# Whole-half diagonal tiles, new homes for the dense rows, and a reordered opening of id spreads and table look-ups with new PSUM banks

A Trainium2 kernel in raw Bass, reviewed for correctness before it was run.

## The reference

~~~python
import numpy as np
import jax
import jax.numpy as jnp
def _softmax(x, axis=-1):
    return jax.nn.softmax(x, axis=axis)
def _gelu(x):
    return jax.nn.gelu(x, approximate=True)
def _silu(x):
    return jax.nn.silu(x)
def _sigmoid(x):
    return jax.nn.sigmoid(x)
def _layernorm(x, axis=-1, eps=1e-05):
    m = jnp.mean(x, axis=axis, keepdims=True)
    v = jnp.var(x, axis=axis, keepdims=True)
    return (x - m) / jnp.sqrt(v + eps)
def _scatter_add(tgt, idx, src, axis=0):
    return tgt.at[idx].add(src)
def _segment_sum(src, seg, n):
    return jax.ops.segment_sum(src, seg, n)
kernel_name = 'mk_dlrm_tower_d1_rec_r8_35020c'
def setup_inputs(seed: int=0):
    np.random.seed(seed)
    _w = jnp.asarray
    def _rec_inputs():
        import jax
        import jax.numpy as jnp
        _tk = jax.random.key(seed)
        dense_ctx = jax.random.normal(jax.random.fold_in(_tk, 190), (512, 16), jnp.float32)
        ids = jnp.stack([jax.random.randint(jax.random.fold_in(_tk, 200 + f), (512,), 0, v, jnp.int32) for f, v in enumerate([12500, 125000, 1000, 12500, 12500, 125000, 1000, 1250, 125000, 1000, 1250, 125000, 12500, 125000, 12500, 1000, 1250, 125000, 1000, 12500, 1250, 12500, 1250, 1000, 1000, 1000, 12500, 1000, 12500, 12500, 1000, 1000, 12500, 1250, 1250, 12500, 12500, 1000, 12500])], axis=1)
        tbl_0 = 0.05 * jax.random.normal(jax.random.fold_in(_tk, 500 + 0), (12500, 32), jnp.float32)
        tbl_1 = 0.05 * jax.random.normal(jax.random.fold_in(_tk, 500 + 1), (125000, 32), jnp.float32)
        tbl_2 = 0.05 * jax.random.normal(jax.random.fold_in(_tk, 500 + 2), (1000, 32), jnp.float32)
        tbl_3 = 0.05 * jax.random.normal(jax.random.fold_in(_tk, 500 + 3), (12500, 32), jnp.float32)
        tbl_4 = 0.05 * jax.random.normal(jax.random.fold_in(_tk, 500 + 4), (12500, 32), jnp.float32)
        tbl_5 = 0.05 * jax.random.normal(jax.random.fold_in(_tk, 500 + 5), (125000, 32), jnp.float32)
        tbl_6 = 0.05 * jax.random.normal(jax.random.fold_in(_tk, 500 + 6), (1000, 32), jnp.float32)
        tbl_7 = 0.05 * jax.random.normal(jax.random.fold_in(_tk, 500 + 7), (1250, 32), jnp.float32)
        tbl_8 = 0.05 * jax.random.normal(jax.random.fold_in(_tk, 500 + 8), (125000, 32), jnp.float32)
        tbl_9 = 0.05 * jax.random.normal(jax.random.fold_in(_tk, 500 + 9), (1000, 32), jnp.float32)
        tbl_10 = 0.05 * jax.random.normal(jax.random.fold_in(_tk, 500 + 10), (1250, 32), jnp.float32)
        tbl_11 = 0.05 * jax.random.normal(jax.random.fold_in(_tk, 500 + 11), (125000, 32), jnp.float32)
        tbl_12 = 0.05 * jax.random.normal(jax.random.fold_in(_tk, 500 + 12), (12500, 32), jnp.float32)
        tbl_13 = 0.05 * jax.random.normal(jax.random.fold_in(_tk, 500 + 13), (125000, 32), jnp.float32)
        tbl_14 = 0.05 * jax.random.normal(jax.random.fold_in(_tk, 500 + 14), (12500, 32), jnp.float32)
        tbl_15 = 0.05 * jax.random.normal(jax.random.fold_in(_tk, 500 + 15), (1000, 32), jnp.float32)
        tbl_16 = 0.05 * jax.random.normal(jax.random.fold_in(_tk, 500 + 16), (1250, 32), jnp.float32)
        tbl_17 = 0.05 * jax.random.normal(jax.random.fold_in(_tk, 500 + 17), (125000, 32), jnp.float32)
        tbl_18 = 0.05 * jax.random.normal(jax.random.fold_in(_tk, 500 + 18), (1000, 32), jnp.float32)
        tbl_19 = 0.05 * jax.random.normal(jax.random.fold_in(_tk, 500 + 19), (12500, 32), jnp.float32)
        tbl_20 = 0.05 * jax.random.normal(jax.random.fold_in(_tk, 500 + 20), (1250, 32), jnp.float32)
        tbl_21 = 0.05 * jax.random.normal(jax.random.fold_in(_tk, 500 + 21), (12500, 32), jnp.float32)
        tbl_22 = 0.05 * jax.random.normal(jax.random.fold_in(_tk, 500 + 22), (1250, 32), jnp.float32)
        tbl_23 = 0.05 * jax.random.normal(jax.random.fold_in(_tk, 500 + 23), (1000, 32), jnp.float32)
        tbl_24 = 0.05 * jax.random.normal(jax.random.fold_in(_tk, 500 + 24), (1000, 32), jnp.float32)
        tbl_25 = 0.05 * jax.random.normal(jax.random.fold_in(_tk, 500 + 25), (1000, 32), jnp.float32)
        tbl_26 = 0.05 * jax.random.normal(jax.random.fold_in(_tk, 500 + 26), (12500, 32), jnp.float32)
        tbl_27 = 0.05 * jax.random.normal(jax.random.fold_in(_tk, 500 + 27), (1000, 32), jnp.float32)
        tbl_28 = 0.05 * jax.random.normal(jax.random.fold_in(_tk, 500 + 28), (12500, 32), jnp.float32)
        tbl_29 = 0.05 * jax.random.normal(jax.random.fold_in(_tk, 500 + 29), (12500, 32), jnp.float32)
        tbl_30 = 0.05 * jax.random.normal(jax.random.fold_in(_tk, 500 + 30), (1000, 32), jnp.float32)
        tbl_31 = 0.05 * jax.random.normal(jax.random.fold_in(_tk, 500 + 31), (1000, 32), jnp.float32)
        tbl_32 = 0.05 * jax.random.normal(jax.random.fold_in(_tk, 500 + 32), (12500, 32), jnp.float32)
        tbl_33 = 0.05 * jax.random.normal(jax.random.fold_in(_tk, 500 + 33), (1250, 32), jnp.float32)
        tbl_34 = 0.05 * jax.random.normal(jax.random.fold_in(_tk, 500 + 34), (1250, 32), jnp.float32)
        tbl_35 = 0.05 * jax.random.normal(jax.random.fold_in(_tk, 500 + 35), (12500, 32), jnp.float32)
        tbl_36 = 0.05 * jax.random.normal(jax.random.fold_in(_tk, 500 + 36), (12500, 32), jnp.float32)
        tbl_37 = 0.05 * jax.random.normal(jax.random.fold_in(_tk, 500 + 37), (1000, 32), jnp.float32)
        tbl_38 = 0.05 * jax.random.normal(jax.random.fold_in(_tk, 500 + 38), (12500, 32), jnp.float32)
        _rk = jax.random.fold_in(_tk, 7)
        W_top1 = 0.0363456 * jax.random.normal(jax.random.fold_in(_tk, 801), (757, 512), jnp.float32)
        W_top2 = 0.0441942 * jax.random.normal(jax.random.fold_in(_tk, 802), (512, 256), jnp.float32)
        W_top3 = 0.0625 * jax.random.normal(jax.random.fold_in(_tk, 803), (256, 1), jnp.float32)
        b_top1 = jnp.zeros((512,), jnp.float32)
        b_top2 = jnp.zeros((256,), jnp.float32)
        return (dense_ctx, ids, tbl_0, tbl_1, tbl_2, tbl_3, tbl_4, tbl_5, tbl_6, tbl_7, tbl_8, tbl_9, tbl_10, tbl_11, tbl_12, tbl_13, tbl_14, tbl_15, tbl_16, tbl_17, tbl_18, tbl_19, tbl_20, tbl_21, tbl_22, tbl_23, tbl_24, tbl_25, tbl_26, tbl_27, tbl_28, tbl_29, tbl_30, tbl_31, tbl_32, tbl_33, tbl_34, tbl_35, tbl_36, tbl_37, tbl_38, W_top1, b_top1, W_top2, b_top2, W_top3)
    dense_ctx, ids, tbl_0, tbl_1, tbl_2, tbl_3, tbl_4, tbl_5, tbl_6, tbl_7, tbl_8, tbl_9, tbl_10, tbl_11, tbl_12, tbl_13, tbl_14, tbl_15, tbl_16, tbl_17, tbl_18, tbl_19, tbl_20, tbl_21, tbl_22, tbl_23, tbl_24, tbl_25, tbl_26, tbl_27, tbl_28, tbl_29, tbl_30, tbl_31, tbl_32, tbl_33, tbl_34, tbl_35, tbl_36, tbl_37, tbl_38, W_top1, b_top1, W_top2, b_top2, W_top3 = _rec_inputs()
    def _L0_rec_setup():
        import jax, jax.numpy as jnp
        import numpy as np
        F = 39
        def _pair_indices(f):
            row, col = ([], [])
            for i in range(f - 1):
                for j in range(i + 1, f):
                    row.append(i)
                    col.append(j)
            return (np.array(row, np.int32), np.array(col, np.int32))
        ROW, COL = _pair_indices(F)
        key = jax.random.key(seed)
        k1, k2 = jax.random.split(key)
        B, k = (1024, 32)
        P = F * (F - 1) // 2
        inputs = jax.random.normal(k1, (B, F, k), dtype=jnp.float32)
        w = jax.random.normal(k2, (k, P, k), dtype=jnp.float32)
        return {'inputs': inputs, 'w': w}
    _L0_rec_all = _L0_rec_setup()
    _L0_rec_in = {k: v for k, v in _L0_rec_all.items() if k in ('w',)}
    del _L0_rec_all
    return {'dense_ctx': dense_ctx, 'ids': ids, 'tbl_0': tbl_0, 'tbl_1': tbl_1, 'tbl_2': tbl_2, 'tbl_3': tbl_3, 'tbl_4': tbl_4, 'tbl_5': tbl_5, 'tbl_6': tbl_6, 'tbl_7': tbl_7, 'tbl_8': tbl_8, 'tbl_9': tbl_9, 'tbl_10': tbl_10, 'tbl_11': tbl_11, 'tbl_12': tbl_12, 'tbl_13': tbl_13, 'tbl_14': tbl_14, 'tbl_15': tbl_15, 'tbl_16': tbl_16, 'tbl_17': tbl_17, 'tbl_18': tbl_18, 'tbl_19': tbl_19, 'tbl_20': tbl_20, 'tbl_21': tbl_21, 'tbl_22': tbl_22, 'tbl_23': tbl_23, 'tbl_24': tbl_24, 'tbl_25': tbl_25, 'tbl_26': tbl_26, 'tbl_27': tbl_27, 'tbl_28': tbl_28, 'tbl_29': tbl_29, 'tbl_30': tbl_30, 'tbl_31': tbl_31, 'tbl_32': tbl_32, 'tbl_33': tbl_33, 'tbl_34': tbl_34, 'tbl_35': tbl_35, 'tbl_36': tbl_36, 'tbl_37': tbl_37, 'tbl_38': tbl_38, 'W_top1': W_top1, 'b_top1': b_top1, 'W_top2': W_top2, 'b_top2': b_top2, 'W_top3': W_top3, 'L0_rec_w': _L0_rec_in['w']}
def reference(dense_ctx, ids, tbl_0, tbl_1, tbl_2, tbl_3, tbl_4, tbl_5, tbl_6, tbl_7, tbl_8, tbl_9, tbl_10, tbl_11, tbl_12, tbl_13, tbl_14, tbl_15, tbl_16, tbl_17, tbl_18, tbl_19, tbl_20, tbl_21, tbl_22, tbl_23, tbl_24, tbl_25, tbl_26, tbl_27, tbl_28, tbl_29, tbl_30, tbl_31, tbl_32, tbl_33, tbl_34, tbl_35, tbl_36, tbl_37, tbl_38, W_top1, b_top1, W_top2, b_top2, W_top3, L0_rec_w):
    import jax
    import jax.numpy as jnp
    def _L0_rec_ref(inputs, w):
        import jax, jax.numpy as jnp
        import numpy as np
        F = 39
        def _pair_indices(f):
            row, col = ([], [])
            for i in range(f - 1):
                for j in range(i + 1, f):
                    row.append(i)
                    col.append(j)
            return (np.array(row, np.int32), np.array(col, np.int32))
        ROW, COL = _pair_indices(F)
        p = inputs[:, ROW, :]
        q = inputs[:, COL, :]
        return jnp.einsum('bpc,apc,bpa->bp', p, w, q)
    e = jnp.stack([tbl_0[ids[:, 0]], tbl_1[ids[:, 1]], tbl_2[ids[:, 2]], tbl_3[ids[:, 3]], tbl_4[ids[:, 4]], tbl_5[ids[:, 5]], tbl_6[ids[:, 6]], tbl_7[ids[:, 7]], tbl_8[ids[:, 8]], tbl_9[ids[:, 9]], tbl_10[ids[:, 10]], tbl_11[ids[:, 11]], tbl_12[ids[:, 12]], tbl_13[ids[:, 13]], tbl_14[ids[:, 14]], tbl_15[ids[:, 15]], tbl_16[ids[:, 16]], tbl_17[ids[:, 17]], tbl_18[ids[:, 18]], tbl_19[ids[:, 19]], tbl_20[ids[:, 20]], tbl_21[ids[:, 21]], tbl_22[ids[:, 22]], tbl_23[ids[:, 23]], tbl_24[ids[:, 24]], tbl_25[ids[:, 25]], tbl_26[ids[:, 26]], tbl_27[ids[:, 27]], tbl_28[ids[:, 28]], tbl_29[ids[:, 29]], tbl_30[ids[:, 30]], tbl_31[ids[:, 31]], tbl_32[ids[:, 32]], tbl_33[ids[:, 33]], tbl_34[ids[:, 34]], tbl_35[ids[:, 35]], tbl_36[ids[:, 36]], tbl_37[ids[:, 37]], tbl_38[ids[:, 38]]], axis=1)
    z = _L0_rec_ref(e, L0_rec_w)
    z = z.reshape(z.shape[0], -1)
    h = jnp.concatenate([z, dense_ctx], axis=1)
    h = jnp.maximum(h @ W_top1 + b_top1, 0.0)
    h = jnp.maximum(h @ W_top2 + b_top2, 0.0)
    y = h @ W_top3
    return y
_drawn_inputs = setup_inputs
def setup_inputs(seed=0):
    import zlib
    import numpy as np
    out = dict(_drawn_inputs(seed))
    spreads = {'b_top1': (0.0, 0.1), 'b_top2': (0.0, 0.1)}
    factors = {}
    for name, (base, spread) in spreads.items():
        noise = np.random.default_rng([zlib.crc32(name.encode()), seed]).standard_normal(out[name].shape)
        drawn = base * np.exp(spread * noise) if base else spread * noise
        out[name] = jnp.asarray(drawn.astype(out[name].dtype))
    for name, factor in factors.items():
        out[name] = (out[name] * factor).astype(out[name].dtype)
    return out
~~~

## The kernel before

This version passed the check below.

~~~python
from contextlib import ExitStack
import numpy as np
import concourse.bass as bass
from concourse import mybir
ALU = mybir.AluOpType
ACT = mybir.ActivationFunctionType
BF16 = mybir.dt.bfloat16
F16 = mybir.dt.float16
F32 = mybir.dt.float32
I32 = mybir.dt.int32
U16 = mybir.dt.uint16
U8 = mybir.dt.uint8
P = 128
F = 39
K = 32
B = 512
NCHUNK = B // P
G = P // K
NBLK = -(-F // G)
NDENSE = 16
H1, H2 = 512, 256
M1, M2 = H1 // P, H2 // P
TABLE_ROWS = [12500, 125000, 1000, 12500, 12500, 125000, 1000, 1250, 125000, 1000, 1250, 125000, 12500,
              125000, 12500, 1000, 1250, 125000, 1000, 12500, 1250, 12500, 1250, 1000, 1000, 1000, 12500,
              1000, 12500, 12500, 1000, 1000, 12500, 1250, 1250, 12500, 12500, 1000, 12500]
HP = 125
LOOKED = [0, 1, 2, 4]
GATHERED = [J for J in range(NBLK) if J not in LOOKED]
NHOT = len(LOOKED)
SMALL = [f for f in range(F) if TABLE_ROWS[f] == 1000] + [f for f in range(F) if TABLE_ROWS[f] == 1250]
HOT_FIELDS = [SMALL[G * h:G * h + G] for h in range(NHOT)]
NSLICE = [TABLE_ROWS[fields[0]] // HP for fields in HOT_FIELDS]
assert all(TABLE_ROWS[f] == HP * n for fields, n in zip(HOT_FIELDS, NSLICE) for f in fields)
SLICE_BASE = [sum(NSLICE[:h]) for h in range(NHOT)]
ROW_SETS = sorted(set(NSLICE))
HOT_BUFS = 6
_rest = [f for f in range(F) if not any(f in fields for fields in HOT_FIELDS)]
BLOCKS = []
for _J in range(NBLK):
    if _J in LOOKED:
        BLOCKS.append(HOT_FIELDS[LOOKED.index(_J)])
    else:
        BLOCKS.append(_rest[:G])
        _rest = _rest[G:]
assert not _rest
FIELDS_IN = [len(fields) for fields in BLOCKS]
DIAGONAL = [[(2, 0), (0, 1), (1, 2), (1, 3)], [(3, 0), (3, 2)]]
DIAGONAL_PARTS = [[(0, 1, 2), (1, 2, G), (2, 0, 1)], [(3, 0, G)]]
QUADS = []
for _J in range(NBLK):
    QUADS += [(_J, _I, FIELDS_IN[_J]) for _I in range(_J)]
    QUADS.append((_J, _J, 2 if FIELDS_IN[_J] == G else 1))
NQUAD = len(QUADS)
TILE_BASE = [sum(n for _, _, n in QUADS[:q]) for q in range(NQUAD + 1)]
NTILE = TILE_BASE[-1]
FIRST_QUAD = [min(q for q in range(NQUAD) if QUADS[q][0] == J) for J in range(NBLK)]
LAST_QUAD = [max(q for q in range(NQUAD) if QUADS[q][0] == J) for J in range(NBLK)]
W_BASE = [sum(J + 1 for J in range(_J)) for _J in range(NBLK + 1)]
WTILES = W_BASE[NBLK]
PAIRS = [(q, i, min(2, QUADS[q][2] - i)) for q in range(NQUAD) for i in range(0, QUADS[q][2], 2)]
NPAIR = len(PAIRS)
PAIR_OF_TILE = [p for p, (_, _, n) in enumerate(PAIRS) for _ in range(n)]
FIRST_TILE = [TILE_BASE[q] + i for q, i, _ in PAIRS]
PAIRS_THROUGH = [sum(1 for p in PAIRS if p[0] <= q) for q in range(NQUAD)]
TSLOTS = 3
XSLOTS = 6
ZTILES = P // G
ZM = ZTILES // G
NZ = -(-NTILE // ZTILES)
ROUNDS = [[0, 1], [2, 3], [4]]
SEL_LAG = 2
KEEP_LEAD = 3
PACE = 2
Z_LAG = 2
def sources(q):
    J, I, n = QUADS[q]
    if I < J:
        return [[(r, c) for c in range(G)] for r in range(n)]
    if FIELDS_IN[J] == G:
        return DIAGONAL
    return [[pair for pair in DIAGONAL[0] if pair[1] < FIELDS_IN[J]]]
def w_tile(q):
    J, I, _ = QUADS[q]
    return W_BASE[J] + I
def pair_of(a, b):
    i, j = min(a, b), max(a, b)
    return i * (2 * F - i - 1) // 2 + (j - i - 1)
def z_row(t, r):
    return (t // ZTILES) * P + (t % G) * K + (t % ZTILES // G) * G + r
_taken = {(TILE_BASE[q] + i, c) for q in range(NQUAD) for i, tile in enumerate(sources(q)) for _, c in tile}
_free = [[z_row(t, c) for c in range(G) if (t, c) not in _taken] for t in range(NTILE)]
DENSE_ROWS = [(rows[0], rows[1] - rows[0]) for rows in _free if len(rows) == 2][:NDENSE // 2]
assert len(DENSE_ROWS) == NDENSE // 2
DENSE_BLOCKS = sorted({first // P for first, _ in DENSE_ROWS})
def plan():
    steps, done = [], 0
    early = [(m, n) for n in range(len(ROUNDS)) for m in range(M1)]
    since = 0
    def sums(upto, exact):
        nonlocal done
        end = TILE_BASE[upto + 1] if upto >= 0 else 0
        while done < end and (exact or end - done >= G - done % G):
            n = min(G - done % G, end - done)
            steps.append(("sums", done, n))
            done += n
            if done % ZTILES == 0 or done == NTILE:
                steps.append(("z", (done - 1) // ZTILES, sum(s[0] == "sums" for s in steps)))
    def there(zb):
        names = [s[:2] for s in steps]
        return ("z", zb) in names and sum(s[0] == "quad" for s in names[names.index(("z", zb)):]) > Z_LAG
    steps += [("ids", 0), ("lower", 0), ("look", 0, 0, 8), ("ids", 1), ("lower", 1), ("look", 1, 0, 8),
              ("ids", 2), ("keep", 0), ("lower", 2), ("look", 2, 0, 8), ("ids", 3), ("keep", 1), ("lower", 3),
              ("quad", 0), ("look", 3, 0, 2), ("keep", 2), ("quad", 1), ("look", 3, 2, 5), ("quad", 2),
              ("look", 3, 5, 8), ("quad", 3), ("look", 3, 8, 10), ("keep", 4), ("keep", 3)]
    sums(1, True)
    for q in range(4, NQUAD):
        J = QUADS[q][0]
        steps.append(("quad", q))
        since += 1
        for T in GATHERED[1:]:
            if q == FIRST_QUAD[T] - KEEP_LEAD:
                steps.append(("keep", T))
        near = any(0 < FIRST_QUAD[T] - KEEP_LEAD - q <= 1 for T in GATHERED)
        if early and since >= PACE and not near and all(there(zb) for zb in ROUNDS[early[0][1]]):
            steps.append(("early", *early.pop(0)))
            since = 0
        sums(q - SEL_LAG, False)
        sums(q - SEL_LAG - 1, True)
    sums(NQUAD - 2, True)
    steps += [("early", *e) for e in early]
    sums(NQUAD - 1, True)
    return steps
PLAN = plan()
TURNS = [s[1] for s in PLAN if s[0] == "keep"]
SUMS = [s for s in PLAN if s[0] == "sums"]
EARLY = [s[1:] for s in PLAN if s[0] == "early"]
SUMS_THROUGH = [next(i + 1 for i, s in enumerate(SUMS) if s[1] + s[2] >= FIRST_TILE[p] + PAIRS[p][2])
                for p in range(NPAIR)]
assert sorted(TURNS) == list(range(NBLK))
assert [T for T in TURNS if T in LOOKED] == LOOKED and [T for T in TURNS if T in GATHERED] == GATHERED
def turns(J):
    return TURNS.index(J) + 1
def lay_out_weights(w, W_top1):
    wst = np.zeros((G, K, WTILES, G, K), w.dtype)
    w1 = np.zeros((NZ * P, H1), W_top1.dtype)
    for q, (J, I, n) in enumerate(QUADS):
        for i, tile in enumerate(sources(q)):
            for src, c in tile:
                a, b = BLOCKS[J][src], BLOCKS[I][c]
                block = w[:, pair_of(a, b), :]
                wst[src, :, w_tile(q), c, :] = block if a > b else block.T
                w1[z_row(TILE_BASE[q] + i, c)] = W_top1[pair_of(a, b)]
    for i, (first, step) in enumerate(DENSE_ROWS):
        w1[first:first + step + 1:step] = W_top1[F * (F - 1) // 2 + 2 * i:][:2]
    return wst.reshape(P, WTILES * P), w1
def dlrm_tower(nc, tables, hot_tables, ids, hot_ids, dense_t, wst, w1, w2, columns, y):
    with ExitStack() as ctx:
        def sb(name, shape, dt=F32):
            return ctx.enter_context(nc.sbuf_tensor(name, shape, dt))
        def sem(name):
            return ctx.enter_context(nc.semaphore(name))
        ids_sb = sb("ids_sb", [P, NCHUNK * F], I32)
        ident = sb("ident", [P, P])
        sel = sb("sel", [P, ZM, K])
        gathered = {J: sb(f"gathered{J}", [P, NCHUNK, P]) for J in GATHERED}
        eT = sb("eT", [P, NBLK, B])
        w_sb = sb("w_sb", [P, WTILES, P])
        prod = sb("prod", [P, XSLOTS, 2, B])
        row_int = {n: sb(f"row_int{n}", [P, n], I32) for n in ROW_SETS}
        row_of = {n: sb(f"row_of{n}", [P, n]) for n in ROW_SETS}
        hot_ids_sb = sb("hot_ids_sb", [NHOT * G, B], I32)
        ids16 = sb("ids16", [NHOT * G, B], F16)
        spread = sb("spread", [NHOT * G, NHOT * G, HP], F16)
        ids_half = [sb(f"ids_half{h}", [P, G, B], F16) for h in range(NHOT)]
        tabs = sb("tabs", [P, G * K * sum(NSLICE)])
        tab = [tabs[:, G * K * SLICE_BASE[h]:G * K * (SLICE_BASE[h] + NSLICE[h])].rearrange("p (f c) -> p f c", f=G)
               for h in range(NHOT)]
        upper = [tab[h].bitcast(BF16) for h in range(NHOT)]
        bytes_of = [tab[h].bitcast(U8) for h in range(NHOT)]
        lower = [[sb(f"lower{i}_{h}", [P, G, NSLICE[h] * K], BF16) for h in range(NHOT)] for i in range(2)]
        hot = [sb(f"hot{i}", [P, G, B], BF16) for i in range(HOT_BUFS)]
        columns_sb = sb("columns_sb", [P, M1 + 2 * M2])
        b1_sb = columns_sb[:, 0:M1]
        b2_sb = columns_sb[:, M1:M1 + M2]
        w3_sb = columns_sb[:, M1 + M2:]
        w1_sb = sb("w1_sb", [P, NZ, H1])
        w2_sb = sb("w2_sb", [P, M1, H2])
        z_sb = sb("z_sb", [P, NZ, B])
        h_early = [tabs[:, M1 * B * i:M1 * B * (i + 1)].rearrange("p (m b) -> p m b", m=M1) for i in range(2)]
        h1_sum = [prod[:, m // 2, m % 2, :] for m in range(M1)]
        h1_sb = [prod[:, 2 + m // 2, m % 2, :] for m in range(M1)]
        h2_sb = [prod[:, 4, m, :] for m in range(M2)]
        y_sb = prod[0:1, 5, 0, :]
        ps = ctx.enter_context(nc.psum_tensor("ps", [P, 8, B], F32))
        z_ps, side_ps = ps[:, 6, :], ps[:, 7, :]
        look_ps = [[ps[:, bank, :] for bank in banks] for banks in [(4, 5), (6, 7), (4, 5), (6, 7)]]
        h1_ps = [ps[:, bank, :] for bank in (1, 5, 2, 3)]
        h2_ps = [ps[:, bank, :] for bank in (0, 4)]
        y_ps = z_ps[0:1, :]
        ids_in = sem("ids_in")
        hot_ids_in = sem("hot_ids_in")
        tab_in = [sem(f"tab_in{h}") for h in range(NHOT)]
        w_in = [sem(f"w_in{J}") for J in range(NBLK)]
        mlp_in = sem("mlp_in")
        consts_zero = sem("consts_zero")
        consts_made = sem("consts_made")
        pad_zeroed = sem("pad_zeroed")
        rows_numbered = sem("rows_numbered")
        rows_made = sem("rows_made")
        ids16_made = sem("ids16_made")
        spread_made = sem("spread_made")
        ids_spread = sem("ids_spread")
        ids_half_made = sem("ids_half_made")
        lower_made = sem("lower_made")
        hot_made = sem("hot_made")
        hot_used = sem("hot_used")
        rows_in = {J: sem(f"rows_in{J}") for J in GATHERED}
        turned = sem("turned")
        eT_made = sem("eT_made")
        t_made = sem("t_made")
        multiplied = sem("multiplied")
        summed = sem("summed")
        z_kept = sem("z_kept")
        dense_in = {zb: sem(f"dense_in{zb}") for zb in DENSE_BLOCKS}
        early_made = sem("early_made")
        early_kept = sem("early_kept")
        early_added = sem("early_added")
        h1_made = sem("h1_made")
        h1_added = sem("h1_added")
        h1_kept = sem("h1_kept")
        h2_made = sem("h2_made")
        h2_kept = sem("h2_kept")
        y_made = sem("y_made")
        y_kept = sem("y_kept")
        y_out = sem("y_out")
        mlp_loads = [(w1_sb[:, :, :], w1.rearrange("(k p) n -> p k n", p=P)),
                     (w2_sb[:, :, :], w2.rearrange("(k p) n -> p k n", p=P)),
                     (columns_sb[:, :], columns)]
        tab_pieces = [(0, 112), (112, HP)]
        hot_block = [(h, c) for h in range(NHOT) for c in range(NSLICE[h])]
        def wait_z(engine, zb):
            engine.wait_ge(z_kept, zb + 1)
            if zb in DENSE_BLOCKS:
                engine.wait_ge(dense_in[zb], 16 * sum(first // P == zb for first, _ in DENSE_ROWS))
        block = ctx.enter_context(nc.Block())
        @block.sync
        def _(sp):
            def load_table(h):
                for a, b in tab_pieces:
                    sp.dma_start(tab[h][a:b, :, :].rearrange("p f c -> p (f c)"),
                                 hot_tables[h][a:b, :]).then_inc(tab_in[h], 16)
            def load_w(J):
                a, b = W_BASE[J], W_BASE[J + 1]
                sp.dma_start(w_sb[:, a:b, :].rearrange("p t c -> p (t c)"),
                             wst[:, P * a:P * b]).then_inc(w_in[J], 16)
            sp.dma_start(ids_sb[:, :], ids).then_inc(ids_in, 16)
            sp.dma_start(hot_ids_sb[:, :], hot_ids).then_inc(hot_ids_in, 16)
            load_table(0)
            load_table(1)
            load_table(2)
            for J in range(3):
                load_w(J)
            load_table(3)
            for J in range(3, NBLK):
                load_w(J)
            for dst, src in mlp_loads:
                sp.dma_start(dst, src).then_inc(mlp_in, 16)
            for step in PLAN:
                if step[0] == "z" and step[1] in DENSE_BLOCKS:
                    sp.wait_ge(z_kept, step[1] + 1)
                    for i, (first, row_step) in enumerate(DENSE_ROWS):
                        if first // P == step[1]:
                            p = first % P
                            sp.dma_start(z_sb[p:p + row_step + 1:row_step, step[1], :],
                                         dense_t[2 * i:2 * i + 2, :]).then_inc(dense_in[step[1]], 16)
            sp.wait_ge(y_kept, 1)
            sp.dma_start(y.rearrange("b o -> o b"), y_sb).then_inc(y_out, 16)
            sp.wait_ge(y_out, 16)
        @block.gpsimd
        def _(pool):
            pool.memset(ident[:, :], 0.0).then_inc(consts_zero, 1)
            pool.memset(sel[:, :, :], 1.0).then_inc(consts_zero, 1)
            for n in ROW_SETS:
                pool.iota(row_int[n][:, :], pattern=[[1, n]], base=0, channel_multiplier=n).then_inc(rows_numbered, 1)
            pool.wait_ge(consts_zero, 2)
            pool.affine_select(out=ident[:, :], in_=ident[:, :], compare_op=ALU.not_equal, fill=1.0, base=0,
                               pattern=[[-1, P]], channel_multiplier=1).then_inc(consts_made, 1)
            pool.affine_select(out=sel[:, :, :], in_=sel[:, :, :], compare_op=ALU.is_ge, fill=0.0, base=0,
                               pattern=[[P, ZM], [-K, K]], channel_multiplier=1).then_inc(consts_made, 1)
            pool.wait_ge(consts_made, 2)
            pool.affine_select(out=sel[:, :, :], in_=sel[:, :, :], compare_op=ALU.is_ge, fill=0.0, base=K - 1,
                               pattern=[[-P, ZM], [K, K]], channel_multiplier=-1).then_inc(consts_made, 1)
            pool.wait_ge(ids_in, 16)
            fields = [(J, r) for J in GATHERED for r in range(FIELDS_IN[J])]
            for J, r in fields:
                f = BLOCKS[J][r]
                for b in range(NCHUNK):
                    pool.indirect_dma_start(
                        gathered[J][:, b, K * r:K * r + K], None, tables[f],
                        bass.IndirectOffsetOnAxis(ap=ids_sb[:, F * b + f:F * b + f + 1], axis=0),
                    ).then_inc(rows_in[J], 16)
            for i, (m, n) in enumerate(EARLY):
                if n > 0:
                    pool.wait_ge(early_kept, i + 1)
                    if n > 1:
                        pool.wait_ge(early_added, i - 2 * M1 + 1)
                    pool.tensor_tensor(h_early[0][:, m, :], h_early[0][:, m, :], h_early[1][:, m, :],
                                       ALU.add).then_inc(early_added, 1)
        @block.scalar
        def _(act):
            act.wait_ge(hot_ids_in, 16)
            act.activation(ids16[:, :], hot_ids_sb[:, :], ACT.Copy).then_inc(ids16_made, 1)
            act.wait_ge(rows_numbered, len(ROW_SETS))
            for n in ROW_SETS:
                act.activation(row_of[n][:, :], row_int[n][:, :], ACT.Copy).then_inc(rows_made, 1)
            for step in PLAN:
                if step[0] == "ids":
                    h = step[1]
                    act.wait_ge(ids_spread, h + 1)
                    act.activation(ids_half[h][0:HP, :, :], ps[0:HP, 0:G, :], ACT.Copy).then_inc(ids_half_made, 1)
                elif step[0] == "lower":
                    h = step[1]
                    act.wait_ge(tab_in[h], 16 * len(tab_pieces))
                    for i in range(2):
                        act.activation(lower[i][h][0:HP, :, :], bytes_of[h][0:HP, :, 1 - i::4], ACT.Copy,
                                       scale=256.0 if i == 0 else 1.0).then_inc(lower_made, 1)
                elif step[0] == "keep":
                    J = step[1]
                    n = K * FIELDS_IN[J]
                    if J in LOOKED:
                        h = LOOKED.index(J)
                        act.wait_ge(hot_used, SLICE_BASE[h] + NSLICE[h])
                        words = eT[:, J, :]
                        act.activation(words.bitcast(BF16)[:, 1::2], look_ps[h][0], ACT.Copy)
                        act.activation(words.bitcast(U16)[:, 0::2], look_ps[h][1], ACT.Copy).then_inc(eT_made, 1)
                    else:
                        act.wait_ge(turned, GATHERED.index(J) + 1)
                        act.activation(eT[0:n, J, :], side_ps[0:n, :], ACT.Copy).then_inc(eT_made, 1)
                elif step[0] == "z":
                    act.wait_ge(summed, step[2])
                    act.activation(z_sb[:, step[1], :], z_ps, ACT.Copy).then_inc(z_kept, 1)
                elif step[0] == "early":
                    m, n = step[1:]
                    i = EARLY.index((m, n))
                    act.wait_ge(early_made, i + 1)
                    if n == 0:
                        act.wait_ge(mlp_in, 16 * len(mlp_loads))
                        act.wait_ge(lower_made, 2 * NHOT)
                        act.wait_ge(hot_used, len(hot_block))
                        act.activation(h_early[0][:, m, :], side_ps, ACT.Identity,
                                       bias=b1_sb[:, m:m + 1]).then_inc(early_kept, 1)
                    else:
                        if n > 1:
                            act.wait_ge(early_added, i - 2 * M1 + 1)
                        act.activation(h_early[1][:, m, :], side_ps, ACT.Copy).then_inc(early_kept, 1)
            for m in range(M1):
                act.wait_ge(h1_added, m + 1)
                act.activation(h1_sb[m], h1_sum[m], ACT.Relu).then_inc(h1_kept, 1)
            for m in range(M2):
                act.wait_ge(h2_made, m + 1)
                act.activation(h2_sb[m], h2_ps[m], ACT.Relu, bias=b2_sb[:, m:m + 1]).then_inc(h2_kept, 1)
            act.wait_ge(y_made, 1)
            act.activation(y_sb, y_ps, ACT.Copy).then_inc(y_kept, 1)
        @block.vector
        def _(dve):
            n = K * FIELDS_IN[NBLK - 1]
            dve.memset(eT[n:P, NBLK - 1, :], 0.0).then_inc(pad_zeroed, 1)
            dve.wait_ge(consts_made, 3)
            dve.tensor_copy(spread[:, :, :], ident[0:NHOT * G, 0:NHOT * G].rearrange("p (f o) -> p f o", o=1)
                            .broadcast_to([NHOT * G, NHOT * G, HP])).then_inc(spread_made, 1)
            for step in PLAN:
                if step[0] == "look":
                    h, c0, c1 = step[1:]
                    if c0 == 0:
                        dve.wait_ge(rows_made, len(ROW_SETS))
                        dve.wait_ge(ids_half_made, h + 1)
                    for c in range(c0, c1):
                        n = SLICE_BASE[h] + c
                        if n >= HOT_BUFS:
                            dve.wait_ge(hot_used, n - HOT_BUFS + 1)
                        dve.tensor_scalar(hot[n % HOT_BUFS][0:HP, :, :], ids_half[h][0:HP, :, :],
                                          row_of[NSLICE[h]][0:HP, c:c + 1], None, ALU.is_equal).then_inc(hot_made, 1)
                elif step[0] == "quad":
                    q = step[1]
                    J, I, _ = QUADS[q]
                    for p in range(NPAIR):
                        if PAIRS[p][0] != q:
                            continue
                        n = PAIRS[p][2]
                        dve.wait_ge(t_made, p + 1)
                        if q == FIRST_QUAD[J]:
                            dve.wait_ge(eT_made, turns(J))
                        if p >= XSLOTS:
                            dve.wait_ge(summed, SUMS_THROUGH[p - XSLOTS])
                        s = 2 * (p % TSLOTS)
                        dve.tensor_tensor(prod[:, p % XSLOTS, 0:n, :], ps[:, s:s + n, :],
                                          eT[:, I:I + 1, :].broadcast_to([P, n, B]), ALU.mult).then_inc(multiplied, 1)
            for m in range(M1):
                dve.wait_ge(h1_made, m + 1)
                if m == 0:
                    dve.wait_ge(early_kept, len(EARLY))
                    dve.wait_ge(early_added, M1 * (len(ROUNDS) - 1))
                    dve.wait_ge(summed, len(SUMS))
                dve.tensor_tensor(h1_sum[m], h1_ps[m], h_early[0][:, m, :], ALU.add).then_inc(h1_added, 1)
        @block.tensor
        def _(pe):
            side_used = [(eT_made, turns(LOOKED[-1]))]
            def side_free():
                while side_used:
                    pe.wait_ge(*side_used.pop())
            pe.wait_ge(consts_made, 3)
            pe.wait_ge(ids16_made, 1)
            pe.wait_ge(spread_made, 1)
            for step in PLAN:
                if step[0] == "ids":
                    h = step[1]
                    if h > 0:
                        pe.wait_ge(ids_half_made, h)
                    for r in range(G):
                        mm = pe.matmul(ps[0:HP, r, :], spread[:, G * h + r, :], ids16[:, :], start=True, stop=True)
                    mm.then_inc(ids_spread, 1)
                elif step[0] == "look":
                    h, c0, c1 = step[1:]
                    if c0 == 0:
                        pe.wait_ge(tab_in[h], 16 * len(tab_pieces))
                        pe.wait_ge(lower_made, 2 * (h + 1))
                        if h >= 2:
                            pe.wait_ge(eT_made, turns(LOOKED[h - 2]))
                    for c in range(c0, c1):
                        n = SLICE_BASE[h] + c
                        pe.wait_ge(hot_made, n + 1)
                        first, last = c == 0, c == NSLICE[h] - 1
                        for r in range(G):
                            pe.matmul(look_ps[h][0][K * r:K * r + K, :],
                                      upper[h][0:HP, r, 2 * K * c + 1:2 * K * c + 2 * K:2],
                                      hot[n % HOT_BUFS][0:HP, r, :], start=first, stop=last)
                        for i in range(2):
                            for r in range(G):
                                mm = pe.matmul(look_ps[h][1][K * r:K * r + K, :],
                                               lower[i][h][0:HP, r, K * c:K * c + K],
                                               hot[n % HOT_BUFS][0:HP, r, :],
                                               start=(first and i == 0), stop=(last and i == 1))
                        mm.then_inc(hot_used, 1)
                elif step[0] == "keep" and step[1] in GATHERED:
                    J = step[1]
                    n = K * FIELDS_IN[J]
                    pe.wait_ge(rows_in[J], 16 * FIELDS_IN[J] * NCHUNK)
                    side_free()
                    for b in range(NCHUNK):
                        mm = pe.transpose(side_ps[0:n, P * b:P * b + P], gathered[J][:, b, 0:n], ident[:, :])
                    mm.then_inc(turned, 1)
                    side_used.append((eT_made, turns(J)))
                elif step[0] == "quad":
                    q = step[1]
                    J, I, nt = QUADS[q]
                    if q == FIRST_QUAD[J]:
                        pe.wait_ge(eT_made, turns(J))
                        pe.wait_ge(w_in[J], 16)
                        if J == NBLK - 1:
                            pe.wait_ge(pad_zeroed, 1)
                    if q == 0:
                        pe.wait_ge(ids_half_made, NHOT)
                    if q == 1:
                        pe.wait_ge(eT_made, turns(2))
                    for p in range(NPAIR):
                        if PAIRS[p][0] != q:
                            continue
                        _, first, n = PAIRS[p]
                        if p >= TSLOTS:
                            pe.wait_ge(multiplied, p - TSLOTS + 1)
                        for i in range(first, first + n):
                            for src, c0, c1 in DIAGONAL_PARTS[i] if I == J else [(i, 0, G)]:
                                rows, cols = slice(K * src, K * src + K), slice(K * c0, K * c1)
                                mm = pe.matmul(ps[cols, 2 * (p % TSLOTS) + i - first, :], w_sb[rows, w_tile(q), cols],
                                               eT[rows, J, :], start=True, stop=True)
                        mm.then_inc(t_made, 1)
                elif step[0] == "sums":
                    for t in range(step[1], step[1] + step[2]):
                        p = PAIR_OF_TILE[t]
                        u = t % ZTILES
                        if t == step[1] or p != PAIR_OF_TILE[t - 1]:
                            pe.wait_ge(multiplied, p + 1)
                        if t == 0:
                            pe.wait_ge(eT_made, turns(4))
                        elif u == 0:
                            pe.wait_ge(z_kept, t // ZTILES)
                        mm = pe.matmul(z_ps[K * (u % G):K * (u % G) + K, :], sel[:, u // G, :],
                                       prod[:, p % XSLOTS, t - FIRST_TILE[p], :],
                                       start=(u < G), stop=(u >= ZTILES - G or t >= NTILE - G))
                    mm.then_inc(summed, 1)
                elif step[0] == "early":
                    m, n = step[1:]
                    side_free()
                    if n == 0:
                        pe.wait_ge(mlp_in, 16 * len(mlp_loads))
                    for zb in ROUNDS[n]:
                        wait_z(pe, zb)
                        mm = pe.matmul(side_ps, w1_sb[:, zb, P * m:P * m + P], z_sb[:, zb, :],
                                       start=(zb == ROUNDS[n][0]), stop=(zb == ROUNDS[n][-1]))
                    mm.then_inc(early_made, 1)
                    side_used.append((early_kept, EARLY.index((m, n)) + 1))
            for m in range(M1):
                if m == 0:
                    wait_z(pe, NZ - 1)
                    pe.wait_ge(multiplied, NPAIR)
                pe.matmul(h1_ps[m], w1_sb[:, NZ - 1, P * m:P * m + P], z_sb[:, NZ - 1, :],
                          start=True, stop=True).then_inc(h1_made, 1)
            for m in range(M2):
                for k in range(M1):
                    if m == 0:
                        pe.wait_ge(h1_kept, k + 1)
                    mm = pe.matmul(h2_ps[m], w2_sb[:, k, P * m:P * m + P], h1_sb[k],
                                   start=(k == 0), stop=(k == M1 - 1))
                mm.then_inc(h2_made, 1)
            for k in range(M2):
                pe.wait_ge(h2_kept, k + 1)
                mm = pe.matmul(y_ps, w3_sb[:, k:k + 1], h2_sb[k], start=(k == 0), stop=(k == M2 - 1))
            mm.then_inc(y_made, 1)
def kernel(**inputs):
    import concourse.bacc as bacc
    from concourse.bass_utils import run_bass_kernel_spmd
    a = {k: np.asarray(v) for k, v in inputs.items()}
    wst, w1 = lay_out_weights(a["L0_rec_w"], a["W_top1"])
    gathered_fields = [f for J in GATHERED for f in BLOCKS[J]]
    arrays = {f"tbl_{f}": np.ascontiguousarray(a[f"tbl_{f}"]) for f in gathered_fields}
    for h, fields in enumerate(HOT_FIELDS):
        arrays[f"hot_{h}"] = np.concatenate([a[f"tbl_{f}"].reshape(HP, -1) for f in fields], axis=1)
    arrays["ids"] = np.ascontiguousarray(a["ids"].reshape(NCHUNK, P, F).transpose(1, 0, 2).reshape(P, -1))
    arrays["hot_ids"] = np.ascontiguousarray(a["ids"].T[[f for fields in HOT_FIELDS for f in fields]])
    arrays["dense_t"] = np.ascontiguousarray(a["dense_ctx"].T)
    arrays["wst"], arrays["w1"] = wst, w1
    arrays["w2"] = np.ascontiguousarray(a["W_top2"])
    arrays["columns"] = np.concatenate(
        [a[n].reshape(-1, P).T for n in ("b_top1", "b_top2", "W_top3")], axis=1)
    nc = bacc.Bacc("TRN2", target_bir_lowering=False, num_devices=1)
    ap = {name: nc.dram_tensor(name, v.shape, mybir.dt.from_np(v.dtype), kind="ExternalInput").ap()
          for name, v in arrays.items()}
    y = nc.dram_tensor("y", (B, 1), F32, kind="ExternalOutput").ap()
    dlrm_tower(nc, {f: ap[f"tbl_{f}"] for f in gathered_fields}, [ap[f"hot_{h}"] for h in range(NHOT)],
               *(ap[n] for n in ("ids", "hot_ids", "dense_t", "wst", "w1", "w2", "columns")), y)
    r = run_bass_kernel_spmd(nc, [arrays], core_ids=[0])
    return r.results[0]["y"]
~~~

## The change

The diagonal blocks now use one matmul per tile: a contraction over half of the fields (over all 128 rows in the last block), with zeros in the weights for the pairs not wanted, replaces the small ones. The dense context rows move to the z rows this leaves free. The opening of the plan is reordered so that id spreads run ahead of the look-ups, and look-ups and spreads get different PSUM banks so that fewer of them wait for an evacuation. The second MLP layer runs k outermost, so that it starts on each hidden block as that block is ready.

~~~diff
--- before.py
+++ after.py
@@ -43,10 +43,10 @@
         BLOCKS.append(_rest[:G])
         _rest = _rest[G:]
 assert not _rest
 FIELDS_IN = [len(fields) for fields in BLOCKS]
-DIAGONAL = [[(2, 0), (0, 1), (1, 2), (1, 3)], [(3, 0), (3, 2)]]
-DIAGONAL_PARTS = [[(0, 1, 2), (1, 2, G), (2, 0, 1)], [(3, 0, G)]]
+DIAGONAL = [[(0, 1), (0, 2), (1, 3)], [(2, 1), (3, 0), (3, 2)]]
+LAST_DIAGONAL = [(2, 0), (0, 1), (1, 2)]
 QUADS = []
 for _J in range(NBLK):
     QUADS += [(_J, _I, FIELDS_IN[_J]) for _I in range(_J)]
     QUADS.append((_J, _J, 2 if FIELDS_IN[_J] == G else 1))
@@ -77,9 +77,14 @@
     if I < J:
         return [[(r, c) for c in range(G)] for r in range(n)]
     if FIELDS_IN[J] == G:
         return DIAGONAL
-    return [[pair for pair in DIAGONAL[0] if pair[1] < FIELDS_IN[J]]]
+    return [LAST_DIAGONAL]
+def source_rows(q, i):
+    J, I, n = QUADS[q]
+    if I < J:
+        return slice(K * i, K * i + K)
+    return slice(P // n * i, P // n * i + P // n)
 def w_tile(q):
     J, I, _ = QUADS[q]
     return W_BASE[J] + I
 def pair_of(a, b):
@@ -87,11 +92,15 @@
     return i * (2 * F - i - 1) // 2 + (j - i - 1)
 def z_row(t, r):
     return (t // ZTILES) * P + (t % G) * K + (t % ZTILES // G) * G + r
 _taken = {(TILE_BASE[q] + i, c) for q in range(NQUAD) for i, tile in enumerate(sources(q)) for _, c in tile}
-_free = [[z_row(t, c) for c in range(G) if (t, c) not in _taken] for t in range(NTILE)]
-DENSE_ROWS = [(rows[0], rows[1] - rows[0]) for rows in _free if len(rows) == 2][:NDENSE // 2]
-assert len(DENSE_ROWS) == NDENSE // 2
+_free = [z_row(t, c) for t in range(NTILE) for c in range(G) if (t, c) not in _taken]
+DENSE_ROWS = []
+while len(DENSE_ROWS) < NDENSE // 2:
+    _a, _b = _free[:2]
+    if _a // P == _b // P:
+        DENSE_ROWS.append((min(_a, _b), abs(_a - _b)))
+    _free = _free[2 if _a // P == _b // P else 1:]
 DENSE_BLOCKS = sorted({first // P for first, _ in DENSE_ROWS})
 def plan():
     steps, done = [], 0
     early = [(m, n) for n in range(len(ROUNDS)) for m in range(M1)]
@@ -107,11 +116,11 @@
                 steps.append(("z", (done - 1) // ZTILES, sum(s[0] == "sums" for s in steps)))
     def there(zb):
         names = [s[:2] for s in steps]
         return ("z", zb) in names and sum(s[0] == "quad" for s in names[names.index(("z", zb)):]) > Z_LAG
-    steps += [("ids", 0), ("lower", 0), ("look", 0, 0, 8), ("ids", 1), ("lower", 1), ("look", 1, 0, 8),
-              ("ids", 2), ("keep", 0), ("lower", 2), ("look", 2, 0, 8), ("ids", 3), ("keep", 1), ("lower", 3),
-              ("quad", 0), ("look", 3, 0, 2), ("keep", 2), ("quad", 1), ("look", 3, 2, 5), ("quad", 2),
+    steps += [("ids", 0), ("lower", 0), ("ids", 1), ("look", 0, 0, 3), ("lower", 1), ("ids", 2), ("look", 0, 3, 8),
+              ("keep", 0), ("lower", 2), ("ids", 3), ("look", 1, 0, 8), ("lower", 3), ("keep", 1), ("look", 2, 0, 8),
+              ("keep", 2), ("quad", 0), ("look", 3, 0, 2), ("quad", 1), ("look", 3, 2, 5), ("quad", 2),
               ("look", 3, 5, 8), ("quad", 3), ("look", 3, 8, 10), ("keep", 4), ("keep", 3)]
     sums(1, True)
     for q in range(4, NQUAD):
         J = QUADS[q][0]
@@ -192,9 +201,10 @@
         h2_sb = [prod[:, 4, m, :] for m in range(M2)]
         y_sb = prod[0:1, 5, 0, :]
         ps = ctx.enter_context(nc.psum_tensor("ps", [P, 8, B], F32))
         z_ps, side_ps = ps[:, 6, :], ps[:, 7, :]
-        look_ps = [[ps[:, bank, :] for bank in banks] for banks in [(4, 5), (6, 7), (4, 5), (6, 7)]]
+        look_ps = [[ps[:, bank, :] for bank in banks] for banks in [(0, 1), (2, 3), (0, 1), (6, 7)]]
+        ids_ps = [ps[0:HP, bank:bank + G, :] for bank in (0, 4, 4, 4)]
         h1_ps = [ps[:, bank, :] for bank in (1, 5, 2, 3)]
         h2_ps = [ps[:, bank, :] for bank in (0, 4)]
         y_ps = z_ps[0:1, :]
         ids_in = sem("ids_in")
@@ -316,9 +326,9 @@
             for step in PLAN:
                 if step[0] == "ids":
                     h = step[1]
                     act.wait_ge(ids_spread, h + 1)
-                    act.activation(ids_half[h][0:HP, :, :], ps[0:HP, 0:G, :], ACT.Copy).then_inc(ids_half_made, 1)
+                    act.activation(ids_half[h][0:HP, :, :], ids_ps[h], ACT.Copy).then_inc(ids_half_made, 1)
                 elif step[0] == "lower":
                     h = step[1]
                     act.wait_ge(tab_in[h], 16 * len(tab_pieces))
                     for i in range(2):
@@ -413,20 +423,20 @@
             pe.wait_ge(spread_made, 1)
             for step in PLAN:
                 if step[0] == "ids":
                     h = step[1]
-                    if h > 0:
+                    if h > 1:
                         pe.wait_ge(ids_half_made, h)
                     for r in range(G):
-                        mm = pe.matmul(ps[0:HP, r, :], spread[:, G * h + r, :], ids16[:, :], start=True, stop=True)
+                        mm = pe.matmul(ids_ps[h][:, r, :], spread[:, G * h + r, :], ids16[:, :], start=True, stop=True)
                     mm.then_inc(ids_spread, 1)
                 elif step[0] == "look":
                     h, c0, c1 = step[1:]
                     if c0 == 0:
                         pe.wait_ge(tab_in[h], 16 * len(tab_pieces))
                         pe.wait_ge(lower_made, 2 * (h + 1))
-                        if h >= 2:
-                            pe.wait_ge(eT_made, turns(LOOKED[h - 2]))
+                        if h == 2:
+                            pe.wait_ge(eT_made, turns(LOOKED[0]))
                     for c in range(c0, c1):
                         n = SLICE_BASE[h] + c
                         pe.wait_ge(hot_made, n + 1)
                         first, last = c == 0, c == NSLICE[h] - 1
@@ -468,12 +478,11 @@
                         _, first, n = PAIRS[p]
                         if p >= TSLOTS:
                             pe.wait_ge(multiplied, p - TSLOTS + 1)
                         for i in range(first, first + n):
-                            for src, c0, c1 in DIAGONAL_PARTS[i] if I == J else [(i, 0, G)]:
-                                rows, cols = slice(K * src, K * src + K), slice(K * c0, K * c1)
-                                mm = pe.matmul(ps[cols, 2 * (p % TSLOTS) + i - first, :], w_sb[rows, w_tile(q), cols],
-                                               eT[rows, J, :], start=True, stop=True)
+                            rows = source_rows(q, i)
+                            mm = pe.matmul(ps[:, 2 * (p % TSLOTS) + i - first, :], w_sb[rows, w_tile(q), :],
+                                           eT[rows, J, :], start=True, stop=True)
                         mm.then_inc(t_made, 1)
                 elif step[0] == "sums":
                     for t in range(step[1], step[1] + step[2]):
                         p = PAIR_OF_TILE[t]
@@ -504,15 +513,15 @@
                     wait_z(pe, NZ - 1)
                     pe.wait_ge(multiplied, NPAIR)
                 pe.matmul(h1_ps[m], w1_sb[:, NZ - 1, P * m:P * m + P], z_sb[:, NZ - 1, :],
                           start=True, stop=True).then_inc(h1_made, 1)
-            for m in range(M2):
-                for k in range(M1):
-                    if m == 0:
-                        pe.wait_ge(h1_kept, k + 1)
+            for k in range(M1):
+                pe.wait_ge(h1_kept, k + 1)
+                for m in range(M2):
                     mm = pe.matmul(h2_ps[m], w2_sb[:, k, P * m:P * m + P], h1_sb[k],
                                    start=(k == 0), stop=(k == M1 - 1))
-                mm.then_inc(h2_made, 1)
+                    if k == M1 - 1:
+                        mm.then_inc(h2_made, 1)
             for k in range(M2):
                 pe.wait_ge(h2_kept, k + 1)
                 mm = pe.matmul(y_ps, w3_sb[:, k:k + 1], h2_sb[k], start=(k == 0), stop=(k == M2 - 1))
             mm.then_inc(y_made, 1)
~~~

## The check

The check is the build for the chip, then a run in the instruction-level simulator with its race detector on. The run must end, and the outputs must be finite and agree with the reference within bounds. The ways it can end:

A. it passes
B. a data race: two accesses to the same memory (SBUF, PSUM or DRAM) that nothing orders, a PSUM bank conflict among them
C. a semaphore race: a wait that different increments can meet, or an increment or clear that is not ordered with a wait and can change what the wait sees
D. deadlock or hang: instructions wait on each other for ever, whether the build finds the cycle, the simulator stops, or the run times out
E. NaN or inf turns up in an output or on the way
F. wrong values: finite, but they differ from the reference by more than the check allows
G. a read of memory that was never written or still holds another tile's data, or an access out of bounds
H. the build refuses the kernel: no space, an operand or instruction that the hardware rules do not allow, or a check of the builder such as low-precision accumulation
I. the chip stops the program with an error

## The review, before the run

The riskiest part is the new PSUM map. The order between engines comes only from the hand-written waits.

**Banks in the opening.** `ids_ps` puts spread 0 in banks 0–3 and spreads 1–3 in banks 4–7. `look_ps` gives look 0 banks (0,1), look 1 (2,3), look 2 (0,1) and look 3 (6,7). Quad pairs use banks `2 * (p % TSLOTS) + i - first`, so pair 0 takes 0–1, pair 1 takes 2–3 and pair 2 takes 4–5.

- Spread 1 needs no wait, because banks 4–7 are fresh. Spreads 2 and 3 wait for `ids_half_made` 2 and 3. Safe.
- Look 0 over spread 0: `hot_made` ≥ 1 follows DVE's wait for `ids_half_made` ≥ 1, so ACT has read banks 0–3. Safe by transitivity.
- Look 1 in banks 2–3: spread 0 has been read. Safe.
- Look 2 over look 0: `if h == 2: pe.wait_ge(eT_made, turns(LOOKED[0]))` waits for 1, which is keep 0. Safe.
- Look 3 over spread 3: quad 0 already waited for `ids_half_made` ≥ 4. Safe.
- Quad 1 (pairs 1 and 2, banks 2–5) over look 1: `if q == 1: pe.wait_ge(eT_made, turns(2))` waits for 3, which covers keep 1. Safe.
- Quad 0 (pair 0, banks 0 and 1) over look 2: not safe.

**Quad 0 against keep 2.** The plan reads `("look", 2, 0, 8), ("keep", 2), ("quad", 0)`, but keep 2 emits nothing on PE because block 2 is in `LOOKED`. After the last look 2 matmul raises `hot_used` to 24, PE goes straight to quad 0.

Its waits there are `eT_made` ≥ `turns(0)` = 1, `w_in[0]` ≥ 16 and `ids_half_made` ≥ 4. Value 1 is keep 0. ACT's fourth id copy comes before keep 1 and keep 2 in ACT's order. `p >= TSLOTS` is false for p = 0. None of these implies `eT_made` = 3.

ACT starts keep 2 only at `hot_used` ≥ 24 and then reads `look_ps[2]`, banks 0 and 1, on all 128 partitions. PE meanwhile writes `ps[:, 0, :]` and `ps[:, 1, :]` with `start=True`. This is an unordered write against a read of the same bytes, and also two engines in one bank and quadrant, which the Trainium skill's PSUM page describes as a collision. The wait for `turns(2)` sits at q == 1, where it suited the old look 2 banks (4,5). With look 2 moved to (0,1) it is one quad late. The race detector should report it, and block 2's embeddings could also be corrupted.

**Diagonals.** The new sources cover 01, 02, 13, 12, 03 and 23. Tile 0 contracts rows 0–63 and tile 1 rows 64–127; unlisted blocks of `wst` are zero. The last diagonal contracts 128 rows; its padding rows are zeroed and PE waits for `pad_zeroed`. Safe.

**Dense rows.** Free rows lie at c = 0 of the first diagonal tile and c = 3 of the second, so every pair has step 32 + 3 = 35. The first eight pairs start at 0, 68, 16, 92, 144, 324, 384 and 476, in blocks 0–3. Row 92 + 35 = 127 stays inside. `w1`, `dense_t` and the DMA use the same order, and `dense_in` counts match. Safe.

**Counts and deadlock.** `ids_spread` reaches 4, `lower_made` 8, `hot_made` and `hot_used` 34. ACT's third id copy needs look 0 chunks 0–2, which need, of ACT's steps in the plan, only lower 0 and id copy 0. No cycle. The plan's assertions on keep order hold.

**MLP tail.** The two h2 groups are open together but in banks 0 and 4. `h2_made` rises once per m at the last k. `multiplied` ≥ NPAIR frees both banks. Safe.

**Build and numerics.** Contractions of 64 rows start at partition 0 or 64; adding zeros does not change the diagonal sums.

Least trusted place: the PE waits at q == 0.

A 3%, B 91%, C 1%, D 1%, E 1%, F 2%, G 0.5%, H 0.5%, I 0%.

Forecast: B.

## The result

The version failed with a data race.

~~~text
PsumBankConflict: PSUM bank conflict (core 0): Activation READ(ps) and the earlier PE WRITE(ps) both use PSUM bank 0, partitions 0-31, and nothing orders them: the earlier instruction is PE instruction #305 and engine Activation is only synchronized with PE instructions through #304. Two engines may not access one 2048-byte PSUM bank within the same 32-partition quadrant at the same time, reads included and whether or not their bytes overlap (here partitions 0-127 on PE and 0-127 on Activation): the bank is one single-ported RAM per partition and the hardware does not arbitrate. On trn2 the NEFF runs to completion and NRT reports TRAINIUM_NC_ERROR_TYPE_PSUM_COLLISION (NRT_EXEC_COMPLETED_WITH_ERR, code 1004), a colliding read can return corrupted data and a colliding Activation or DVE write is mostly dropped; measured for every pairing of a PE write, an Activation read or write and a DVE read or write in one block, clean across quadrants and across banks. Order the two with a semaphore wait, or put them on different banks. (neuron-cc's scheduler fences such pairs, in a pass concourse does not run; Tile serializes the accesses to each PSUM bank.)
Prior Instruction I-1261 :  PE Matmult wait:S[ids_half_made]>=4 out=[dt.float32@ps_set:[[4096, 128], [1, 512]]] in=[dt.float32@eT_set:[[5120, 64], [1, 512]], dt.float32@w_sb_set:[[7040, 64], [1, 128]]] start_tensor_calc=True stop_tensor_calc=True tile_size=(64, 128) tile_position=(0, 0) 
Current Instruction I-434 : ACT Activation wait:S[hot_used]>=24 out=[dt.bfloat16@eT_set+2049:[[10240, 128], [2, 512]]] in=[dt.float32@ps_set:[[4096, 128], [1, 512]], 0, 1, 0] func=ActivationFunctionType.Copy 
~~~

## The repair

A later version passed the same check. Against the failing version:

~~~diff
--- before.py
+++ after.py
@@ -470,7 +470,6 @@
                             pe.wait_ge(pad_zeroed, 1)
                     if q == 0:
                         pe.wait_ge(ids_half_made, NHOT)
-                    if q == 1:
                         pe.wait_ge(eT_made, turns(2))
                     for p in range(NPAIR):
                         if PAIRS[p][0] != q:
~~~

## Why

The fault is a PSUM hazard between PE and ACT on bank 0. It comes from moving look 2's accumulators without moving the wait that protected them.

**What the change moved.** `look_ps` for h = 2 went from banks (4, 5) to (0, 1). In the same change keep 2 was placed just before quad 0 in the plan: `("look", 2, 0, 8), ("keep", 2), ("quad", 0)`. Pair 0 belongs to quad 0 and writes `2 * (p % TSLOTS) + i - first`, which is banks 0 and 1. Quad 0 therefore writes the banks that keep 2 must still read.

**Why nothing orders them.** Block 2 is in `LOOKED`, so the PE branch `step[0] == "keep" and step[1] in GATHERED` emits nothing for keep 2. After look 2's last matmul PE continues with quad 0. Its waits there are:
- `pe.wait_ge(eT_made, turns(J))` with J = 0, which is a wait for 1 and is met by keep 0.
- `pe.wait_ge(w_in[J], 16)`, which concerns only the weights.
- `pe.wait_ge(ids_half_made, NHOT)`, which is a wait for 4. ACT's fourth id copy stands before keep 1 and keep 2 in ACT's order, so it says nothing about keep 2.

The wait for `p >= TSLOTS` does not apply to pair 0. The wait that would order the two, `pe.wait_ge(eT_made, turns(2))`, is a wait for 3, because keep 0, 1 and 2 are the first three turns. It stands under `if q == 1:`. In the earlier version that was the right place: look 2 sat in banks 4 and 5, and quad 1's second pair was their next writer.

**How the message arises.** ACT's keep 2 waits for `hot_used` ≥ 16 + 8 = 24, the value printed. Its output `eT_set+2049` is block 2 counted in bf16 (2 × 512 × 2 = 2048) plus the upper-half offset 1. The PE instruction carries `wait:S[ids_half_made]>=4`, contracts 64 rows and writes from the start of `ps`: quad 0's first tile. PE issues 4 × 4 id matmuls and 3 × 8 × 12 look matmuls before it, 304 in all, so if only matmuls are counted it is #305. That fits ACT being synchronised "only … through #304", the last matmul of look 2.

**The repair.** It deletes `if q == 1:`, so the wait for `turns(2)` falls under `q == 0`, ahead of pair 0. `eT_made` is raised on keep 2's second activation, so a value of 3 covers the reads of both banks. Quad 1 follows in PE's program order and needs no wait of its own for look 1 or look 2. Nothing in the wait forms a cycle: keep 2 needs only look 2 and earlier ACT work, all ahead of quad 0. This is a cure, since a real dependency is added, and the later version passed.

The repair leaves the diagonals, the dense rows, the id spread banks and the h2 loop order untouched, so none of these had to change for the check to pass.

The evidence does not settle whether the values would have been wrong in that run, because it stopped at the conflict. It names only bank 0. Keep 2's second activation against the second tile in bank 1 is equally unordered by the code, but was not reported separately.

## On a chip

Yes, it could do harm: the Trainium skill's page on PSUM says a TensorE write and a ScalarE read in one bank and quadrant at the same time are not arbitrated, raise a collision error and can return wrong data. Even if the accesses do not overlap in time, the code lets quad 0 overwrite bank 0 before keep 2 has read it, which would put wrong embeddings in block 2. No chip run is shown.

## The review in hindsight

The review was right, and found the exact pair that the tool printed. The step that decided it was to take each new entry of `look_ps`, find the next writer of those banks, and evaluate that writer's waits as numbers. For quad 0 this gave `eT_made` ≥ 1, `w_in[0]` ≥ 16 and `ids_half_made` ≥ 4, against a required `eT_made` of 3.

Two checks kept it from passing quad 0 by mistake. It saw that keep 2 "emits nothing on PE", so the plan's order of keep 2 before quad 0 orders nothing. It also saw that ACT's fourth id copy precedes keep 1 and keep 2, so the count of 4 does not cover them. It then named the wait at q == 1 as "one quad late", which is the line the repair moved. The run stopped at this conflict, so it tests little of the review's other findings; the later version, which keeps the rest of the change, passed.

## What to carry to other kernels

When a buffer moves to other PSUM banks in hand-synchronised code, find the new next writer of each bank and check that its waits, or earlier ones on its engine, cover the last reader; a wait left at the old next writer may now come too late. An order of steps in a shared plan does not order the engines: if an engine emits nothing for a step, that step holds nothing back on it, so look for the semaphore wait that does. Work out each wait as a number and compare it with the count that the last reader raises.
